# A change to a kernel

A Trainium2 kernel in Tile. Each change is traced through the code before it is run; then its result is given, and at the end why.

## The inputs

From the reference program:

~~~python
kernel_name = 'mk_flamingo_gated_d2_seqx_r2_5f9576'
~~~

The reference program's inputs, by name, type and shape:

~~~text
x: float32 [8, 100, 512]
ctx_1024: float32 [8, 722, 512]
mask_BxS2_ik0: int32 [8, 722]
g_xattn: float32 [2]
g_ffn: float32 [2]
L0_xattn_Wq: float32 [512, 512]
L0_xattn_bq: float32 [512]
L0_xattn_Wk: float32 [512, 512]
L0_xattn_bk: float32 [512]
L0_xattn_Wv: float32 [512, 512]
L0_xattn_bv: float32 [512]
L0_ffn_w1_w: float32 [2048, 512]
L0_ffn_w1_s: float32 [2048]
L0_ffn_w2_w: float32 [2048, 512]
L0_ffn_w2_s: float32 [2048]
L0_ffn_h1_w: float32 [2048, 2048]
L0_ffn_h1_s: float32 [2048]
L0_ffn_h2_w: float32 [2048, 2048]
L0_ffn_h2_s: float32 [2048]
L0_ffn_w3_w: float32 [512, 2048]
L0_ffn_w3_s: float32 [512]
L1_xattn_Wq: float32 [512, 512]
L1_xattn_bq: float32 [512]
L1_xattn_Wk: float32 [512, 512]
L1_xattn_bk: float32 [512]
L1_xattn_Wv: float32 [512, 512]
L1_xattn_bv: float32 [512]
L1_xattn_Wo: float32 [512, 512]
L1_xattn_bo: float32 [512]
L1_ffn_w_gate: float32 [2048, 512]
L1_ffn_w_up: float32 [2048, 512]
L1_ffn_w_down: float32 [512, 2048]
~~~

## The kernel

This version passes the check below.

~~~python
import math
from contextlib import ExitStack
import concourse.bass as bass
import concourse.tile as tile
from concourse import mybir
from concourse._compat import with_exitstack
from concourse.masks import make_identity
F32 = mybir.dt.float32
F32R = mybir.dt.float32r
BF16 = mybir.dt.bfloat16
FP8 = mybir.dt.float8e4
I32 = mybir.dt.int32
U16 = mybir.dt.uint16
AF = mybir.ActivationFunctionType
ALU = mybir.AluOpType
AX = mybir.AxisListType
PSUM = bass.MemoryType.PSUM
ET = mybir.EngineType
ORDERED = {ET.PE, ET.DVE, ET.Activation, ET.Pool, ET.SP}
B, S, D = 8, 100, 512
SK = 722
H, W = 16, 32
T = B * S
P = 128
KC = D // P
HID = 2048
HC = HID // P
HALF = SK // 2
NK = 6
PARTS = ([(0, 384), (384, 338)], [(0, 242), (242, 240), (482, 240)])
KEYS = (
    [(c * P, min(P, SK - c * P)) for c in range(NK)],
    [(0, 122)] + [(122 + c * 120, 120) for c in range(NK - 1)],
)
TH, BH = T // 2, B // 2
EPS = 1e-5
MASK_C = 10000.0
MAGIC = 12582912.0
LOWEST = -3.0e38
HIGH = 1.0 - 2.0**-13
LEAP = 4096.0
MM = 1.0 / 600
def flow(tc: tile.TileContext, a: dict, out: bass.AP, verdict):
    nc = tc.nc
    short = verdict is not None
    top = ExitStack()
    top.enter_context(tc.manual_schedule(engines=ORDERED))
    def pool(es, name, bufs=1, side="left", **kw):
        name = name if short else name + "_all"
        return es.enter_context(
            tc.tile_pool(name=name, bufs=bufs, side=side, reuse_waits="tile", **kw)
        )
    const = pool(top, "const")
    small = pool(top, "small", 4)
    rows = pool(top, "rows", 2)
    kv_even = pool(top, "kv_even")
    wts = pool(top, "wts")
    xts = pool(top, "xts")
    ps_sc = pool(top, "ps_sc", 4, space=PSUM)
    ps_p = pool(top, "ps_p", 2, space=PSUM)
    ps_t = pool(top, "ps_t", 2, space=PSUM)
    rooms = {}
    def load(name, shape, tag, home=const, src=None):
        t = home.tile(shape, F32, tag=tag, name=tag)
        nc.sync.dma_start(t, a[name] if src is None else src)
        return t
    def room(shape, name, dtype=F32):
        return wts.tile(shape, dtype, tag="w", name=name, bufs=3)
    def more_room(shape, name, dtype=F32):
        return rooms["more"].tile(shape, dtype, tag="w", name=name)
    def half_room(shape, name, dtype=F32):
        return wts.tile(shape, dtype, tag="half", name=name, bufs=2)
    def weights(src, shape, name):
        t = room(shape, name)
        nc.sync.dma_start(t, src)
        return t
    def in_halves(src, name):
        chunks = []
        for h in range(2):
            t = half_room([P, KC // 2, D], name)
            nc.sync.dma_start(t, src[:, h * KC // 2 : (h + 1) * KC // 2, :])
            chunks += [t[:, c, :] for c in range(KC // 2)]
        return chunks
    def four(tag, dtype=F32):
        return [xts.tile([P, TH], dtype, tag=f"{tag}{c}", name=f"{tag}{c}") for c in range(KC)]
    state = {"fill": iter(()), "owed": 0.0, "pace": 1.0, "spare": iter(())}
    def take(us):
        state["owed"] += us * state["pace"]
        while state["owed"] > 0:
            spent = next(state["fill"], None)
            if spent is None:
                state["owed"] = 0.0
                return
            state["owed"] -= spent
    def refill(made, pace=1.0):
        state["fill"] = made
        state["pace"] = pace
        state["owed"] = 0.0
    mv = const.tile([S, B, 2], F32, tag="mv", name="mv")
    def ln_stats(b):
        st = small.tile([S, 6], F32, tag="st", name="st")
        nc.vector.bn_stats(st, x[:, b, :])
        nc.vector.bn_aggr(mv[:, b, :], st)
    def ln_root(b0, b1, by_scalar=False):
        n = b1 - b0
        v = small.tile([S, n], F32, tag="ln_v", name="ln_v")
        nc.vector.tensor_scalar_add(v, mv[:, b0:b1, 1], EPS)
        r = small.tile([S, n], F32, tag="ln_r", name="ln_r")
        if by_scalar:
            nc.scalar.activation(r, v, AF.Sqrt)
            nc.vector.reciprocal(r, r)
        else:
            nc.gpsimd.tensor_tensor(r, v, root[:, :n], ALU.pow)
        return v, r
    def ln_rstd(v, r):
        n = v.shape[1]
        u = small.tile([S, n], F32, tag="ln_u", name="ln_u")
        nc.vector.tensor_mul(u, r, r)
        nc.vector.tensor_mul(u, u, v)
        nc.vector.tensor_scalar(u, u, -0.5, 1.5, ALU.mult, ALU.add)
        rstd = small.tile([S, n], F32, tag="ln_rstd", name="ln_rstd")
        nc.vector.tensor_mul(rstd, r, u)
        return rstd
    def ln_apply(dst, b, rstd):
        nc.vector.tensor_scalar(dst, x[:, b, :], mv[:, b, 0:1], rstd, ALU.subtract, ALU.mult)
    def ln_turned(h, by_scalar):
        rstd = ln_rstd(*ln_root(h * BH, (h + 1) * BH, by_scalar))
        def normal(i):
            xn = rows.tile([S, D], F32, tag="row", name="xn")
            ln_apply(xn, h * BH + i, rstd[:, i : i + 1])
            return xn
        xn = normal(0)
        yield None, None
        for i in range(BH):
            pt = ps_t.tile([P, KC, S], F32, tag="pst", name="ps_xn")
            for c in range(KC):
                nc.tensor.transpose(pt[:, c, :], xn[:, c * P : (c + 1) * P], ident[:S, :S])
            if i + 1 < BH:
                xn = normal(i + 1)
            yield slice(i * S, (i + 1) * S), pt
    ctx_tiles = {}
    def load_ctx(i, part):
        k0, kn = PARTS[i // B][part]
        t = rooms["ctx"].tile([P, KC, PARTS[0][0][1]], F32, tag="ctxT", name=f"ctxT{i}_{part}")
        nc.sync.dma_start(t[:, :, :kn], a["ctxT"][i % B][:, :, k0 : k0 + kn])
        ctx_tiles[i, part] = t
    def split_ctx(i, part, idle=False):
        k0, kn = PARTS[1][part]
        sets = [
            rooms["ctx"].tile([P, KC, PARTS[1][0][1]], F32R, tag=t, name=t, bufs=2)
            for t in ("ctx_h", "ctx_l", "ctx_d")
        ]
        engine = nc.vector if idle else nc.gpsimd
        for half in range(2):
            cs = slice(half * KC // 2, (half + 1) * KC // 2)
            raw = rooms["ctx"].tile([P, KC // 2, PARTS[1][0][1]], F32, tag="ctx_raw", name="ctx_raw")
            nc.sync.dma_start(raw[:, :, :kn], a["ctxT"][i % B][:, cs, k0 : k0 + kn])
            xh, xl, xd = (t[:, cs, :kn] for t in sets)
            if idle:
                nc.scalar.activation(xh, raw[:, :, :kn], AF.Copy, scale=HIGH)
            else:
                nc.gpsimd.tensor_scalar_mul(xh, raw[:, :, :kn], HIGH)
            engine.tensor_sub(xl, raw[:, :, :kn], xh.bitcast(F32))
            if idle:
                nc.scalar.activation(xl, xl.bitcast(F32), AF.Copy, scale=LEAP)
            else:
                nc.gpsimd.tensor_scalar_mul(xl, xl.bitcast(F32), LEAP)
            engine.tensor_sub(xd, xh.bitcast(F32), xl.bitcast(F32))
        ctx_tiles[i, part] = sets
    def split_weights(src, rooms3, name):
        raws = []
        for half in range(2):
            raw = half_room([P, KC // 2, D], name)
            nc.sync.dma_start(raw, src[:, half * KC // 2 : (half + 1) * KC // 2, :])
            raws.append(raw)
        sets = []
        yield sets
        halves = [slice(half * KC // 2, (half + 1) * KC // 2) for half in range(2)]
        sets += [home([P, KC, D], f"{name}_{t}", F32R) for home, t in zip(rooms3, "gm")]
        g, m = sets
        for cs, raw in zip(halves, raws):
            nc.scalar.activation(g[:, cs, :], raw, AF.Copy, scale=HIGH)
        for cs, raw in zip(halves, raws):
            nc.vector.tensor_sub(m[:, cs, :], raw, g[:, cs, :].bitcast(F32))
        yield sets
        d = rooms3[2]([P, KC, D], f"{name}_d", F32R)
        for cs in halves:
            nc.vector.scalar_tensor_tensor(
                d[:, cs, :], m[:, cs, :].bitcast(F32), -LEAP, g[:, cs, :].bitcast(F32), ALU.mult, ALU.add
            )
        sets.append(d)
        yield sets
    def three_passes(ps, n, xs, ws, key_cols, out_cols, keys_move):
        for col, which in ((0, (0, 1)), (256, (2,))):
            for c in range(KC):
                for k in which:
                    x, w = xs[k][:, c, key_cols], ws[k][:, c, out_cols]
                    nc.tensor.matmul(
                        ps[:, col : col + n],
                        w if keys_move else x,
                        x if keys_move else w,
                        start=(c == 0 and k == which[0]),
                        stop=(c == KC - 1 and k == which[-1]),
                    )
                    if (col, c) != (256, KC - 1):
                        yield n / 2400 + 0.016
    def projections(i, wk, wv, bk, more):
        home = rooms["kv_odd"] if i % 2 else kv_even
        layer = i // B
        kT = home.tile([P, KC, SK], F32, tag="kT", name=f"kT{i}")
        v = [home.tile([P, NK, D // 2], F32, tag=f"v{h}", name=f"v{h}_{i}") for h in range(2)]
        if more and not layer:
            load_ctx(i + 1, 0)
        def make_split():
            for part, (k0, kn) in enumerate(PARTS[1]):
                xs = ctx_tiles.pop((i, part))
                if part < 2:
                    split_ctx(i, part + 1)
                elif more:
                    split_ctx(i + 1, 0)
                for oc in range(KC):
                    ps = ps_p.tile([P, 512], F32, tag="ps", name="ps_k")
                    rows_of = slice(oc * P, (oc + 1) * P)
                    yield from three_passes(ps, kn, xs, wk, slice(0, kn), rows_of, True)
                    dst = kT[:, oc, k0 : k0 + kn]
                    nc.scalar.activation(
                        dst, ps[:, :kn], AF.Identity, scale=1.0 + 1.0 / LEAP, bias=bk[:, oc : oc + 1]
                    )
                    nc.vector.scalar_tensor_tensor(
                        dst, ps[:, 256 : 256 + kn], -1.0 / LEAP, dst, ALU.mult, ALU.add
                    )
                    yield kn / 2400 + 0.016
                for half in range(2):
                    cols = slice(half * 256, (half + 1) * 256)
                    for kc, (r0, rn) in enumerate(KEYS[1]):
                        if not k0 <= r0 < k0 + kn:
                            continue
                        ps = ps_p.tile([P, 512], F32, tag="ps", name="ps_v")
                        keys = slice(r0 - k0, r0 - k0 + rn)
                        yield from three_passes(ps[:rn], 256, xs, wv, keys, cols, False)
                        dst = v[half][:rn, kc, :]
                        nc.scalar.activation(dst, ps[:rn, :256], AF.Copy, scale=1.0 + 1.0 / LEAP)
                        nc.vector.scalar_tensor_tensor(
                            dst, ps[:rn, 256:], -1.0 / LEAP, dst, ALU.mult, ALU.add
                        )
                        yield 256 / 2400 + 0.016
        def make():
            for part, (k0, kn) in enumerate(PARTS[layer]):
                cT = ctx_tiles.pop((i, part))
                for oc in range(KC):
                    ps = ps_p.tile([P, 512], F32, tag="ps", name="ps_k")
                    for c in range(KC):
                        nc.tensor.matmul(
                            ps[:, :kn],
                            wk[:, c, oc * P : (oc + 1) * P],
                            cT[:, c, :kn],
                            start=(c == 0),
                            stop=(c == KC - 1),
                        )
                        if c == KC - 1:
                            nc.scalar.activation(
                                kT[:, oc, k0 : k0 + kn],
                                ps[:, :kn],
                                AF.Identity,
                                bias=bk[:, oc : oc + 1],
                            )
                        yield kn * MM
                for kc, (r0, rn) in enumerate(KEYS[layer]):
                    if not k0 <= r0 < k0 + kn:
                        continue
                    ps = ps_p.tile([P, 512], F32, tag="ps", name="ps_v")
                    for c in range(KC):
                        nc.tensor.matmul(
                            ps[:rn, :],
                            cT[:, c, r0 - k0 : r0 - k0 + rn],
                            wv[:, c, :],
                            start=(c == 0),
                            stop=(c == KC - 1),
                        )
                        if c == KC - 1:
                            nc.vector.tensor_copy(v[0][:rn, kc, :], ps[:rn, :256])
                            nc.vector.tensor_copy(v[1][:rn, kc, :], ps[:rn, 256:])
                        yield D * MM
                if more and part == 0:
                    load_ctx(i + 1, 1)
        return kT, v, (make_split if i > B else make)()
    def queries(h, wq, bq, xT, dst, by_scalar=False):
        for cols, pt in ln_turned(h, by_scalar):
            if pt is not None:
                for c in range(KC):
                    if c % 2:
                        nc.scalar.copy(xT[c][:, cols], pt[:, c, :])
                    else:
                        nc.vector.tensor_copy(xT[c][:, cols], pt[:, c, :])
            yield
        for oc in range(KC):
            ps = ps_t.tile([P, 512], F32, tag="pst", name="ps_q")
            for c in range(KC):
                nc.tensor.matmul(
                    ps[:, :TH],
                    wq[c][:, oc * P : (oc + 1) * P],
                    xT[c],
                    start=(c == 0),
                    stop=(c == KC - 1),
                )
            nc.vector.tensor_scalar(
                dst[oc], ps[:, :TH], bq[:, oc : oc + 1], 1.0 / math.sqrt(W), ALU.add, ALU.mult
            )
            yield
    def turned_room():
        return [
            rooms["pT"].tile([P, TH], F32, tag="pT", name="xT", bufs=6) for _ in range(KC)
        ]
    def attention(layer, kv, follow, qT, bias_of, between, wo, bv, bo, pick):
        gate = tg[:S, layer : layer + 1]
        def scores(b, oc, h, kT, bias, ps, m2):
            cols = slice(h * HALF, (h + 1) * HALF)
            q0 = b % BH * S
            sc = []
            for j in range(4):
                rs = slice(j * W, (j + 1) * W)
                t = ps_sc.tile([P, 512], F32, tag="sc", name="sc")
                nc.tensor.matmul(
                    t[:S, :HALF],
                    qT[b // BH][oc][rs, q0 : q0 + S],
                    kT[rs, oc, cols],
                    start=True,
                    stop=True,
                )
                sc.append(t)
            for j in range(4):
                nc.vector.tensor_tensor_reduce(
                    ps[j][:, cols],
                    sc[j][:S, :HALF],
                    bias[:, cols],
                    1.0,
                    LOWEST,
                    ALU.add,
                    ALU.max,
                    m2[:, j, h : h + 1],
                )
        def exponents(oc, ps, m2, sums):
            negm = small.tile([S, 4], F32, tag="negm", name="negm")
            nc.vector.reduce_max(negm, m2, axis=AX.X, negate=True)
            yield
            for j in range(4):
                nc.scalar.activation(
                    ps[j],
                    ps[j],
                    AF.Exp,
                    bias=negm[:, j : j + 1],
                    accum_out=sums[:, 4 * oc + j : 4 * oc + j + 1],
                )
                yield
        def turn(ps, c, vector):
            k0, kn = KEYS[layer][c]
            bank = ps_t.tile([P, 512], F32, tag="pst", name="ps_pT")
            pt = bank[:, : 4 * S].rearrange("p (j s) -> p j s", j=4)
            for j in range(4):
                nc.tensor.transpose(pt[:kn, j, :], ps[j][:, k0 : k0 + kn], ident[:S, :S])
            sb = rooms["pT"].tile([P, 4, S], F32, tag="pT", name="pT", bufs=6)
            if vector and c % 2 == 0:
                nc.vector.tensor_copy(sb[:kn], pt[:kn])
            else:
                nc.scalar.copy(sb[:kn], pt[:kn])
            return sb, bank[:, 4 * S : 5 * S]
        def values(oc, v, pT, o, oT):
            for c, (k0, kn) in enumerate(KEYS[layer]):
                for j in range(4):
                    cols = slice((4 * oc % 8 + j) * W, (4 * oc % 8 + j + 1) * W)
                    nc.tensor.matmul(
                        o[j * W : (j + 1) * W, :],
                        v[oc // 2][:kn, c, cols],
                        pT[c][:kn, j, :],
                        start=(c == 0),
                        stop=(c == NK - 1),
                    )
            nc.vector.tensor_copy(oT[:, oc, :], o)
        def finish(b, oT, sums):
            rinv = small.tile([S, H], F32, tag="rinv", name="rinv")
            nc.vector.reciprocal(rinv, sums)
            yield
            if wo is None:
                pt = ps_t.tile([P, 512], F32, tag="pst", name="ps_ob")
                for c in range(KC):
                    nc.tensor.transpose(pt[:S, c * P : (c + 1) * P], oT[:, c, :], ident)
                yield
                t = rows.tile([S, D], F32, tag="row", name="t")
                nc.vector.tensor_tensor(
                    t.rearrange("s (h w) -> s h w", h=H),
                    pt[:S, :].rearrange("s (h w) -> s h w", h=H),
                    rinv.unsqueeze(2).to_broadcast([S, H, W]),
                    ALU.mult,
                )
                nc.vector.tensor_add(t, t, bv)
            else:
                pr = ps_t.tile([P, 512], F32, tag="pst", name="ps_rT")
                nc.tensor.transpose(pr[:H, :S], rinv, ident[:S, :S])
                yield
                rT = small.tile([H, S], F32, tag="rT", name="rT")
                nc.vector.tensor_copy(rT, pr[:H, :S])
                yield
                pt = ps_t.tile([P, KC, S], F32, tag="pst", name="ps_r")
                for c in range(KC):
                    nc.tensor.matmul(pt[:, c, :], pick[c // 2][:, c % 2, :, :], rT, start=True, stop=True)
                yield
                nc.vector.tensor_mul(oT, oT, pt)
                yield
                ps = ps_t.tile([P, 512], F32, tag="pst", name="ps_wo")
                for c in range(KC):
                    nc.tensor.matmul(
                        ps[:S, :], oT[:, c, :], wo[c], start=(c == 0), stop=(c == KC - 1)
                    )
                yield
                t = rows.tile([S, D], F32, tag="row", name="t")
                nc.vector.tensor_add(t, ps[:S, :], bo)
            yield
            nc.vector.scalar_tensor_tensor(x[:, b, :], t, gate, x[:, b, :], ALU.mult, ALU.add)
            ln_stats(b)
        held = None
        exps = ending = iter(())
        def settle():
            b0, oc0, v0, ps0, oT0, sums0 = held
            vector = layer == 0 or b0 < B - 1
            dealt = (1, 4) if layer and 0 < b0 < B - 1 else (0, 2, 4)
            got = []
            for c in range(NK):
                got.append(turn(ps0, c, vector))
                take(0.74)
                if c in dealt:
                    next(exps, None)
                next(state["spare"], None)
            values(oc0, v0, [g[0] for g in got], got[NK - 2][1], oT0)
            if oc0 < KC - 1:
                return iter(())
            end = finish(b0, oT0, sums0)
            next(end)
            return end
        nxt = kv
        for b in range(B):
            for _ in state["fill"]:
                pass
            kT, v = nxt[:2]
            nxt = follow(b)
            refill(nxt[2], 0.88 if layer and b < B - 1 else 1.0)
            bias = bias_of(b)
            sums = small.tile([S, H], F32, tag="sums", name="sums")
            if layer:
                oT = xts.tile([P, KC, S], F32, tag=f"xc{2 + b % 2}", name="oT")
            else:
                oT = rooms["oT"].tile([P, KC, S], F32, tag="oT", name="oT")
            for oc in range(KC):
                ps = [rooms["p"].tile([S, SK], F32, tag="p", name="p") for _ in range(4)]
                m2 = small.tile([S, 4, 2], F32, tag="m2", name="m2")
                scores(b, oc, 0, kT, bias, ps, m2)
                for i in range(5):
                    next(exps, None)
                    take(0.66)
                    if i:
                        next(ending, None)
                for _ in exps:
                    pass
                scores(b, oc, 1, kT, bias, ps, m2)
                exps = exponents(oc, ps, m2, sums)
                for _ in range(3):
                    take(0.73)
                    next(ending, None)
                for _ in ending:
                    pass
                next(exps)
                between(b, oc)
                if held is not None:
                    ending = settle()
                held = (b, oc, v, ps, oT, sums)
        def last():
            for _ in exps:
                yield
            take(1.5)
            for _ in settle():
                yield
        return last()
    WT = F32R if short else F32
    COST = TH / 2400 * (1 if short else 4) + 0.016
    def block(src, shape, name):
        w = room(shape, name, WT)
        nc.gpsimd.dma_start(w, src)
        return w
    def split(two, cols, src):
        if short:
            nc.scalar.copy(two[0][:, cols], src)
            nc.vector.tensor_sub(two[1][:, cols], src, two[0][:, cols].bitcast(F32))
        else:
            nc.scalar.copy(two[0][:, cols], src)
    HI_LO = (("xa", "xc"), ("xb", "xa")) if short else (("xa",), ("xb",))
    def normalised(h, tags, by_scalar=False):
        xs = list(zip(*[four(t, WT) for t in tags]))
        for cols, pt in ln_turned(h, by_scalar):
            if pt is not None:
                for c in range(KC):
                    split(xs[c], cols, pt[:, c, :])
            yield xs
    def product(acc, w, ins):
        for c, two in enumerate(ins):
            for k, part in enumerate(two):
                nc.tensor.matmul(
                    acc[:, :TH],
                    w[:, c, :],
                    part,
                    start=(c == 0 and k == 0),
                    stop=(c == len(ins) - 1 and k == len(two) - 1),
                )
                if (c, k) < (len(ins) - 1, len(two) - 1):
                    yield COST
    def feed_forward(hf, xs, sets, work, hooks):
        everything = slice(0, TH)
        def parts(home, oc):
            tags = ("hi", "lo") if short else ("hi",)
            return [
                home(oc).tile([P, TH], WT, tag=f"{t}{oc}", name=f"{t}{oc}") for t in tags
            ]
        h = []
        for op in range(HC // 2):
            w = block(a["w12"][op], [P, 2, 2, KC, P], "w12")
            next(work[0], None)
            for j in range(2):
                oc = 2 * op + j
                acc = []
                for m in range(2):
                    acc.append(ps_sc.tile([P, 512], F32, tag="sc", name="ps_h"))
                    yield from product(acc[m], w[:, m, j, :, :], xs)
                    if m == 0:
                        g = homes[1, 0].tile([P, TH], F32, tag="g", name="g", bufs=2)
                        nc.scalar.activation(
                            g, acc[0][:, :TH], AF.Silu, scale=scales["w1_s"][:, oc : oc + 1]
                        )
                        yield COST
                nc.vector.scalar_tensor_tensor(
                    g, acc[1][:, :TH], scales["w2_s"][:, oc : oc + 1], g, ALU.mult, ALU.mult
                )
                two = parts(sets[0], oc)
                split(two, everything, g)
                h.append(two)
                yield COST
        for _ in work[0]:
            pass
        for layer, m in enumerate(("h1", "h2")):
            outs = []
            for oc in range(HC):
                w = block(a[m + "_w"][oc], [P, HC, P], m)
                acc = ps_sc.tile([P, 512], F32, tag="sc", name="ps_h")
                yield from product(acc, w, h)
                g = homes[1, 0].tile([P, TH], F32, tag="g", name="g", bufs=2)
                nc.scalar.activation(
                    g, acc[:, :TH], AF.Gelu, scale=scales[m + "_s"][:, oc : oc + 1]
                )
                two = parts(sets[1 + layer], oc)
                split(two, everything, g)
                outs.append(two)
                for _ in range(1 if layer or oc % 2 else 2):
                    next(work[1 + layer], None)
                yield COST
            h = outs
            for _ in work[1 + layer]:
                pass
        hooks[0]()
        yT = four("xc")
        acc = [ps_sc.tile([P, 512], F32, tag="sc", name="ps_w3") for _ in range(KC)]
        for q in range(HC // KC):
            w = block(a["w3_w"][q], [P, KC, D], "w3")
            if q == HC // KC - 1:
                hooks[1]()
            for oc in range(KC):
                cols = slice(oc * P, (oc + 1) * P)
                for c in range(KC):
                    for k, part in enumerate(h[q * KC + c]):
                        first = q == 0 and c == 0 and k == 0
                        last = q * KC + c == HC - 1 and k == len(h[0]) - 1
                        nc.tensor.matmul(
                            acc[oc][:, :TH], w[:, c, cols], part, start=first, stop=last
                        )
                        yield COST
                if q == HC // KC - 1:
                    nc.scalar.activation(
                        yT[oc], acc[oc][:, :TH], AF.Identity, scale=s3g[:, oc : oc + 1]
                    )
        hooks[2]()
        for i in range(BH):
            pt = ps_t.tile([P, 512], F32, tag="pst", name="ps_y")
            for oc in range(KC):
                nc.tensor.transpose(
                    pt[:S, oc * P : (oc + 1) * P], yT[oc][:, i * S : (i + 1) * S], ident
                )
            yield 0.34
            b = hf * BH + i
            nc.vector.tensor_add(x[:, b, :], x[:, b, :], pt[:S, :])
            ln_stats(b)
        hooks[3]()
    def inspections():
        blocks = [a["w12"][i].rearrange("p a b c d -> p (a b c d)") for i in range(HC // 2)]
        blocks += [a[m][i].rearrange("p a b -> p (a b)") for m in ("h1_w", "h2_w") for i in range(HC)]
        blocks += [a["w3_w"][i].rearrange("p a b -> p (a b)") for i in range(HC // KC)]
        n = HID // 2
        blocks = [src[:, h * n : (h + 1) * n] for src in blocks for h in range(2)]
        home = rooms["seen"]
        seen = home.tile([P, n], I32, tag="seen", name="seen")
        part = home.tile([P, n], I32, tag="part", name="part")
        nc.gpsimd.memset(seen, 0)
        def fetch(src):
            w = home.tile([P, n], F32, tag="w_seen", name="w_seen", bufs=2)
            nc.gpsimd.dma_start(w, src)
            return w
        w_next = fetch(blocks[0])
        for i in range(len(blocks)):
            w = w_next
            if i + 1 < len(blocks):
                w_next = fetch(blocks[i + 1])
            low = w.bitcast(U16).rearrange("p (n two) -> p n two", two=2)[:, :, 0]
            nc.gpsimd.tensor_copy(part, low)
            nc.gpsimd.tensor_tensor(seen, seen, part, ALU.add)
            yield
        worst = small.tile([P, 1], F32, tag="worst", name="worst")
        nc.vector.reduce_max(worst, seen, axis=AX.X)
        pt = ps_t.tile([P, 512], F32, tag="pst", name="ps_seen")
        nc.tensor.transpose(pt[:1, :P], worst, ident)
        most = small.tile([1, 1], F32, tag="most", name="most")
        nc.vector.reduce_max(most, pt[:1, :P], axis=AX.X)
        nc.vector.tensor_scalar_min(verdict, most, 1.0)
        yield
    quant = {}
    NAMES = ("w_gate", "w_up", "w_down")
    def mean_weights():
        for name in NAMES:
            sums = small.tile([P, 8], F32, tag="w_sums", name="w_sums")
            for i in range(8):
                w = half_room([P, HID // 2], name)
                cols = slice(i % 2 * HID // 2, (i % 2 + 1) * HID // 2)
                nc.sync.dma_start(w, a[name][i // 2][:, cols])
                nc.scalar.activation(w, w, AF.Abs, accum_out=sums[:, i : i + 1])
                yield
            row = small.tile([P, 1], F32, tag="w_row", name="w_row")
            nc.vector.reduce_sum(row, sums, axis=AX.X)
            tot = ps_t.tile([P, 512], F32, tag="pst", name="ps_mean")
            nc.tensor.matmul(tot[:, 0:1], ones, row, start=True, stop=True)
            mean = const.tile([P, 1], F32, tag=name + "_m", name=name + "_m")
            nc.vector.tensor_scalar(mean, tot[:, 0:1], 1.0 / (D * HID), 1e-5, ALU.mult, ALU.max)
            inv = const.tile([P, 1], F32, tag=name + "_i", name=name + "_i")
            nc.vector.reciprocal(inv, mean)
            quant[name] = mean, inv
        mg, mu, md = (quant[name][0] for name in NAMES)
        k = [const.tile([P, 1], F32, tag=f"q_k{i}", name=f"q_k{i}") for i in range(3)]
        nc.vector.tensor_scalar_mul(k[0], mg, 0.5 / 127.0)
        nc.vector.tensor_scalar(k[1], mu, k[0], 1.0 / 127.0, ALU.mult, ALU.mult)
        nc.vector.tensor_scalar(k[2], md, tg[:, 3:4], 1.0 / 127.0, ALU.mult, ALU.mult)
        quant["k"] = k
    dram = top.enter_context(
        tc.tile_pool(name="dram" if short else "dram_all", bufs=1, space=bass.MemoryType.DRAM)
    )
    def quantise_weights():
        pieces = [(name, i) for name in NAMES for i in range(8)]
        for name in NAMES:
            quant[name] += (dram.tile([P, 4, HID], FP8, tag=name, name=name + "_dram"),)
        def fetch(name, i):
            w = half_room([P, HID // 2], name)
            cols = slice(i % 2 * HID // 2, (i % 2 + 1) * HID // 2)
            nc.sync.dma_start(w, a[name][i // 2][:, cols])
            return w, cols
        ahead = fetch(*pieces[0])
        yield
        for k, (name, i) in enumerate(pieces):
            w, cols = ahead
            if k + 1 < len(pieces):
                ahead = fetch(*pieces[k + 1])
            nc.vector.tensor_scalar(w, w, quant[name][1], MAGIC, ALU.mult, ALU.add)
            nc.vector.tensor_scalar(w, w, MAGIC, -1.0, ALU.subtract, ALU.max)
            t = rows.tile([P, HID // 2], FP8, tag="row", name="w_small")
            nc.vector.tensor_scalar(t, w, 1.0, None, ALU.min, saturate=False)
            nc.sync.dma_start(quant[name][2][:, i // 2, cols], t)
            yield
    def fetch_quantised():
        for name in NAMES:
            t = more_room([P, 4, HID], name + "_q", FP8)
            nc.sync.dma_start(t, quant[name][2])
            quant[name] = quant[name][:2] + (t,)
    factors = const.tile([S, B, 3], F32, tag="factors", name="factors")
    turned_rows, roots = {}, {}
    def token_roots(b0, b1):
        v, r = ln_root(b0, b1)
        for b in range(b0, b1):
            roots[b] = v[:, b - b0 : b - b0 + 1], r[:, b - b0 : b - b0 + 1]
    def quantised_token_rows(b):
        k = quant["k"]
        rstd = ln_rstd(*roots[b])
        yield
        xn = rows.tile([S, D], F32, tag="row", name="xn4")
        ln_apply(xn, b, rstd)
        yield
        am = small.tile([S, 1], F32, tag="q_am", name="q_am")
        nc.vector.reduce_max(am, xn, axis=AX.X, apply_absolute_value=True)
        nc.vector.tensor_scalar_max(am, am, 1e-5)
        yield
        s = small.tile([S, 1], F32, tag="q_s", name="q_s")
        nc.vector.reciprocal(s, am)
        nc.vector.tensor_scalar_mul(s, s, 127.0)
        nc.vector.tensor_scalar(xn, xn, s, MAGIC, ALU.mult, ALU.add)
        yield
        xq = rows.tile([S, D], BF16, tag="xq", name="xq", bufs=1)
        nc.vector.tensor_scalar(xq, xn, MAGIC, 127.0, ALU.subtract, ALU.min)
        yield
        f = factors[:, b, :]
        nc.vector.tensor_mul(f[:, 0:1], am, k[0][:S])
        nc.vector.tensor_scalar(f[:, 1:2], am, am, k[1][:S], ALU.mult, ALU.mult)
        nc.vector.tensor_scalar_mul(f[:, 2:3], f[:, 1:2], 127.0)
        turned_rows[b] = xq
    def turn_token_rows(b):
        xq = turned_rows[b]
        pt = ps_t.tile([P, 8, S], BF16, tag="pst", name="ps_xq")
        for c in range(KC):
            nc.tensor.transpose(pt[:, c, :], xq[:, c * P : (c + 1) * P], ident_bf[:S, :S])
        if b % 2 == 0:
            turned_rows["pair"] = xts.tile([P, 2, KC, S], BF16, tag=f"xb{b // 2}", name="xqT")
        turned_rows[b] = turned_rows["pair"][:, b % 2]
        nc.scalar.copy(turned_rows[b], pt[:, :KC, :])
    def hidden_rows(b):
        xqT = turned_rows[b]
        h = room([S, HID], "hid")
        m4 = small.tile([S, 4], F32, tag="q_m4", name="q_m4")
        for oc in range(HID // 512):
            cols = slice(oc * 512, (oc + 1) * 512)
            acc = []
            for name, home, tag in (("w_gate", ps_sc, "sc"), ("w_up", ps_p, "ps")):
                ps = home.tile([P, 512], F32, tag=tag, name="ps_gu")
                acc.append(ps)
                for c in range(KC):
                    nc.tensor.matmul(
                        ps[:S, :],
                        xqT[:, c, :],
                        quant[name][2][:, c, cols],
                        start=(c == 0),
                        stop=(c == KC - 1),
                    )
                    if c < KC - 1:
                        yield STEP
                if len(acc) == 1:
                    g = rows.tile([S, 512], F32, tag="row", name="g4")
                    nc.scalar.activation(g, ps[:S, :], AF.Tanh, scale=factors[:, b, 0:1])
                    yield STEP
            nc.vector.scalar_tensor_tensor(g, g, 1.0, acc[0][:S, :], ALU.add, ALU.mult)
            nc.vector.tensor_mul(h[:, cols], g, acc[1][:S, :])
            nc.vector.reduce_max(
                m4[:, oc : oc + 1], h[:, cols], axis=AX.X, apply_absolute_value=True
            )
            yield STEP
        return h, m4
    STEP = D / 2400 + 0.002
    def quantised_hidden(b, h, m4, engine):
        am = small.tile([S, 1], F32, tag="q_am", name="q_am")
        nc.vector.reduce_max(am, m4, axis=AX.X)
        nc.vector.tensor_scalar(am, am, factors[:, b, 1:2], 1e-5, ALU.mult, ALU.max)
        s = small.tile([S, 1], F32, tag="q_s", name="q_s")
        nc.vector.reciprocal(s, am)
        nc.vector.tensor_mul(s, s, factors[:, b, 2:3])
        fd = small.tile([S, 1], F32, tag="fd", name="fd")
        nc.vector.tensor_mul(fd, am, quant["k"][2][:S])
        hq = rooms["q2"].tile([S, HID], BF16, tag="hq", name="hq", bufs=2)
        engine.tensor_scalar(h, h, s, MAGIC, ALU.mult, ALU.add)
        engine.tensor_scalar(hq, h, MAGIC, None, ALU.subtract)
        return hq, fd
    def down_rows(b, hq, fd):
        hqT = rooms["q2"].tile([P, HC, S], BF16, tag="hqT", name="hqT", bufs=2)
        for q in range(2):
            pt = ps_t.tile([P, 8, S], BF16, tag="pst", name="ps_hq")
            for c in range(8):
                k = q * 8 + c
                nc.tensor.transpose(pt[:, c, :], hq[:, k * P : (k + 1) * P], ident_bf[:S, :S])
            nc.scalar.copy(hqT[:, q * 8 : (q + 1) * 8, :], pt)
            yield 0.5
        ps = ps_p.tile([P, 512], F32, tag="ps", name="ps_down")
        for c in range(HC):
            nc.tensor.matmul(
                ps[:S, :],
                hqT[:, c, :],
                quant["w_down"][2][:, c // KC, (c % KC) * D : (c % KC + 1) * D],
                start=(c == 0),
                stop=(c == HC - 1),
            )
            if c < HC - 1:
                yield STEP
        y = rows.tile([S, D], F32, tag="row", name="y4")
        nc.vector.scalar_tensor_tensor(y, ps[:S, :], fd, x[:, b, :], ALU.mult, ALU.add)
        nc.sync.dma_start(out[b], y)
        yield STEP
    def ffn_quantised():
        held = None
        for b in range(B - 1):
            h, m4 = yield from hidden_rows(b)
            now = quantised_hidden(b, h, m4, nc.gpsimd)
            if held is not None:
                yield from down_rows(b - 1, *held)
            held = now
        yield from down_rows(B - 2, *held)
    left, right = ExitStack(), ExitStack()
    if short:
        rooms["seen"] = pool(left, "seen")
    masks = pool(left, "masks", 2)
    rooms["ctx"] = pool(left, "ctx0", 3)
    rooms["kv_odd"] = pool(right, "kv_odd0", side="right")
    rooms["p"] = pool(right, "p0", 8, side="right")
    rooms["pT"] = pool(right, "pT0", side="right")
    rooms["oT"] = pool(right, "oT0", 2, side="right")
    bk = load("L0_bk", [P, KC], "bk0")
    wk = weights(a["L0_Wk"], [P, KC, D], "wk0")
    load_ctx(0, 0)
    wv = weights(a["L0_Wv"], [P, KC, D], "wv0")
    x = const.tile([S, B, D], F32, tag="x", name="x")
    nc.sync.dma_start(x[:, :BH], a["x"][:, :BH])
    wq = in_halves(a["L0_Wq"], "wq0")
    load_ctx(0, 1)
    nc.sync.dma_start(x[:, BH:], a["x"][:, BH:])
    bq = load("L0_bq", [P, KC], "bq0")
    bv = load(None, [S, D], "brow", const, a["L0_bv"].partition_broadcast(S))
    gates = const.tile([P, 4], F32, tag="gates", name="gates")
    nc.sync.dma_start(gates[:, 0:2], a["g_xattn"].partition_broadcast(P))
    nc.sync.dma_start(gates[:, 2:4], a["g_ffn"].partition_broadcast(P))
    ident = const.tile([P, P], F32, tag="ident", name="ident")
    make_identity(nc, ident)
    ident_bf = const.tile([P, P], BF16, tag="ident_bf", name="ident_bf")
    nc.vector.tensor_copy(ident_bf, ident)
    ones = const.tile([P, P], F32, tag="ones", name="ones")
    nc.vector.memset(ones, 1.0)
    zero = const.tile([S, 1], F32, tag="zero", name="zero")
    nc.vector.memset(zero, 0.0)
    root = const.tile([S, BH], F32, tag="root", name="root")
    nc.vector.memset(root, -0.5)
    tg = const.tile([P, 4], F32, tag="tg", name="tg")
    def mask_bias(b):
        mf = masks.tile([S, SK], F32, tag="mask", name="mask")
        mi = mf.bitcast(I32)
        nc.sync.dma_start(mi, a["mask"][b : b + 1, :].partition_broadcast(S))
        nc.vector.tensor_copy(mf, mi)
        mm = small.tile([S, 1], F32, tag="mask_m", name="mask_m")
        nc.vector.reduce_max(mm, mf, axis=AX.X)
        nc.vector.tensor_scalar(mf, mf, mm, MASK_C, ALU.subtract, ALU.mult)
        return mf
    inspected = inspections() if short else iter(())
    biases = {}
    kv = projections(0, wk, wv, bk, True)
    refill(kv[2])
    qT = [four("xa"), four("xb")]
    for b in range(BH):
        ln_stats(b)
    made = queries(0, wq, bq, turned_room(), qT[0])
    next(made)
    take(19.5)
    for i, _ in enumerate(made):
        take(1.1)
        if i >= BH:
            ln_stats(i)
    made = queries(1, wq, bq, turned_room(), qT[1])
    next(made)
    take(2.2)
    for _ in made:
        take(1.1)
    nc.scalar.activation(tg, gates, AF.Tanh)
    biases[0] = mask_bias(0)
    wk1 = weights(a["L1_Wk"], [P, KC, D], "wk1")
    bk1 = load("L1_bk", [P, KC], "bk1")
    later = {}
    def follow0(b):
        if b + 1 < B:
            return projections(b + 1, wk, wv, bk, True)
        load_ctx(B, 2)
        later["kv"] = projections(B, wk1, later["wv"], bk1, False)
        return later["kv"]
    entering = iter(())
    def between0(b, oc):
        nonlocal entering
        for _ in range(3):
            next(inspected, None)
        if oc == 1 and b + 1 < B:
            biases[b + 1] = mask_bias(b + 1)
        if (b, oc) == (B - 2, KC - 1):
            later["wv"] = weights(a["L1_Wv"], [P, KC, D], "wv1")
            entering = normalised(0, HI_LO[0])
        if (b, oc) >= (B - 2, KC - 1):
            later["xs"] = next(entering)
    ending = attention(0, kv, follow0, qT, lambda b: biases[b], between0, None, bv, None, None)
    for _ in inspected:
        pass
    for _ in state["fill"]:
        pass
    left.close()
    scales = {k: load(k, [P, HC], k) for k in ("w1_s", "w2_s", "h1_s", "h2_s")}
    s3g = load(None, [P, KC], "s3", const, a["w3_s"].rearrange("o (c p) -> p (o c)", p=P))
    nc.vector.tensor_scalar_mul(s3g, s3g, tg[:, 2:3])
    homes = {(1, 0): pool(left, "hidden1a")}
    def home_1(oc):
        return homes[1, 2 * oc // HC]
    def home_2(oc):
        return homes[2, 0]
    def nothing():
        pass
    def second_tokens():
        for later["xs"] in normalised(1, HI_LO[1], True):
            yield
    quantising = quantise_weights()
    def beside_second():
        tokens = second_tokens()
        for i in range(HC):
            if i % 3 == 0:
                next(tokens, None)
            next(quantising)
            yield
        for _ in tokens:
            pass
    refill(
        feed_forward(
            0,
            later["xs"],
            (home_1, home_2, home_1),
            (iter(()), mean_weights(), beside_second()),
            [nothing] * 4,
        )
    )
    for _ in ending:
        take(1.1)
    right.close()
    homes[1, 1] = pool(left, "hidden1b")
    homes[2, 0] = pool(right, "hidden2", side="right")
    for _ in state["fill"]:
        pass
    second = {}
    def second_queries():
        wq = in_halves(a["L1_Wq"], "wq1")
        bq = load("L1_bq", [P, KC], "bq1")
        second["bq"] = bq
        second["qT"] = [four("xb")]
        yield from queries(0, wq, bq, four("xc"), second["qT"][0], True)
    def keys_ahead():
        second["wk"] = split_weights(a["L1_Wk"], [more_room] * 3, "wk1")
        next(second["wk"])
        yield
    def make_room():
        left.close()
        rooms["more"] = pool(left, "more", 3)
        rooms["ctx"] = pool(ctx1, "ctx1")
        for sets in second["wk"]:
            second["wk"] = sets
        split_ctx(B + 1, 0, True)
        second["wv"] = split_weights(a["L1_Wv"], [room] * 3, "wv1")
        next(second["wv"])
    def make_values():
        next(second["wv"])
    def make_more_room():
        right.close()
        rooms["kv_odd"] = pool(right, "kv_odd1", side="right")
        rooms["p"] = pool(right, "p1", 8, side="right")
        rooms["pT"] = pool(right, "pT1", side="right")
    def end_values():
        for sets in second["wv"]:
            second["wv"] = sets
    ctx1 = ExitStack()
    refill(
        feed_forward(
            1,
            later["xs"],
            (home_2, home_1, home_2),
            (quantising, second_queries(), keys_ahead()),
            [make_room, make_values, make_more_room, end_values],
        )
    )
    for _ in state["fill"]:
        pass
    second["wq"] = in_halves(a["L1_Wq"], "wq1")
    wo = []
    bo = load(None, [S, D], "brow", const, a["L1_bo"].partition_broadcast(S))
    pick = []
    def output_bias():
        for g in range(2):
            t = xts.tile([H, 2, 4, W], F32, tag=f"xc{g}", name="pick")
            nc.vector.tensor_copy(
                t,
                ident[:H, g * 8 : (g + 1) * 8]
                .rearrange("p (c j) -> p c j", c=2)
                .unsqueeze(3)
                .to_broadcast([H, 2, 4, W]),
            )
            pick.append(t)
        bv = rows.tile([S, D], F32, tag="row", name="bv1")
        nc.sync.dma_start(bv, a["L1_bv"].partition_broadcast(S))
        wo.extend(in_halves(a["L1_Wo"], "wo1"))
        yield
        pt = ps_t.tile([P, KC, S], F32, tag="pst", name="ps_bvT")
        for c in range(KC):
            nc.tensor.transpose(pt[:, c, :], bv[:, c * P : (c + 1) * P], ident[:S, :S])
        bvr = rooms["pT"].tile([P, KC, S], F32, tag="pT", name="bvr", bufs=6)
        nc.vector.tensor_copy(bvr, pt)
        take(0.7)
        ps = ps_t.tile([P, 512], F32, tag="pst", name="ps_bv")
        for c in range(KC):
            nc.tensor.matmul(
                ps[:S, :], bvr[:, c, :], wo[c], start=(c == 0), stop=(c == KC - 1)
            )
        nc.vector.tensor_add(bo, ps[:S, :], bo)
        yield
    def follow1(b):
        if b + 1 < B:
            return projections(B + b + 1, second["wk"], second["wv"], bk1, b + 2 < B)
        ctx1.close()
        rooms["q2"] = pool(left, "q2")
        return None, None, ffn_quantised()
    outputs = output_bias()
    def between1(b, oc):
        if (b, oc) == (0, 0):
            second["qT"].append(four("xa"))
            for _ in queries(1, second["wq"], second["bq"], turned_room(), second["qT"][1]):
                take(0.7)
        if b == 0 and oc < 2:
            next(outputs)
        if (b, oc) == (B - 2, KC - 1):
            fetch_quantised()
        if (b, oc) in rooting:
            token_roots(*rooting[b, oc])
        for _ in state["spare"]:
            pass
        if (b, oc) in turning:
            turn_token_rows(turning[b, oc] - 1)
        if (b, oc) in rounding:
            state["spare"] = quantised_token_rows(rounding[b, oc])
    rooting = {(3, 3): (0, 3), (4, 1): (3, 4), (5, 1): (4, 5), (6, 1): (5, 6), (7, 1): (6, 7)}
    rounding = {(4, 0): 0, (4, 2): 1, (5, 0): 2, (5, 2): 3, (6, 0): 4, (6, 2): 5, (7, 2): 6}
    turning = {(4, 2): 1, (5, 0): 2, (5, 2): 3, (6, 0): 4, (6, 2): 5, (7, 0): 6, (7, 3): 7}
    ending = attention(
        1,
        later["kv"],
        follow1,
        second["qT"],
        lambda b: zero.to_broadcast([S, SK]),
        between1,
        wo,
        None,
        bo,
        pick,
    )
    for _ in ending:
        take(1.1)
    token_roots(B - 1, B)
    for _ in quantised_token_rows(B - 1):
        take(0.8)
    turn_token_rows(B - 1)
    take(1.2)
    made = hidden_rows(B - 1)
    while True:
        try:
            next(made)
            take(0.1)
        except StopIteration as end:
            h, m4 = end.value
            break
    hq, fd = quantised_hidden(B - 1, h, m4, nc.vector)
    for _ in state["fill"]:
        pass
    for _ in down_rows(B - 1, hq, fd):
        pass
    for es in (left, right, top):
        es.close()
@with_exitstack
def flamingo_gated(ctx: ExitStack, tc: tile.TileContext, a: dict, out: bass.AP):
    nc = tc.nc
    keep = ctx.enter_context(tc.tile_pool(name="verdict", bufs=1))
    verdict = keep.tile([1, 1], I32, tag="verdict", name="verdict")
    flow(tc, a, out, verdict)
    general = nc.values_load(verdict[0:1, 0:1], min_val=0, max_val=1)
    with tc.If(general == 1):
        flow(tc, a, out, None)
def _layout(i):
    import numpy as np
    def square(w):
        return w.T.reshape(KC, P, D).transpose(1, 0, 2)
    def column(v):
        return v.reshape(-1, P).T
    def row(v):
        return v.reshape(1, -1)
    def paired(w):
        return w.reshape(HC // 2, 2, P, KC, P).transpose(0, 4, 1, 3, 2)
    def hidden(w):
        return w.reshape(HC, P, HC, P).transpose(0, 3, 2, 1)
    def back(w):
        return w.T.reshape(HC // KC, KC, P, D).transpose(0, 2, 1, 3)
    r = {
        "x": i["x"].transpose(1, 0, 2),
        "ctxT": i["ctx_1024"].transpose(0, 2, 1).reshape(B, KC, P, SK).transpose(0, 2, 1, 3),
        "mask": i["mask_BxS2_ik0"],
        "g_xattn": row(i["g_xattn"]),
        "g_ffn": row(i["g_ffn"]),
        "w12": np.stack([paired(i["L0_ffn_w1_w"]), paired(i["L0_ffn_w2_w"])], axis=2),
        "h1_w": hidden(i["L0_ffn_h1_w"]),
        "h2_w": hidden(i["L0_ffn_h2_w"]),
        "w3_w": back(i["L0_ffn_w3_w"]),
        "w3_s": row(i["L0_ffn_w3_s"]),
        "L1_Wo": square(i["L1_xattn_Wo"]),
        "L1_bo": row(i["L1_xattn_bo"]),
        "w_gate": i["L1_ffn_w_gate"].T.reshape(KC, P, HID),
        "w_up": i["L1_ffn_w_up"].T.reshape(KC, P, HID),
        "w_down": back(i["L1_ffn_w_down"]).reshape(HC // KC, P, HID),
    }
    for k in ("w1_s", "w2_s", "h1_s", "h2_s"):
        r[k] = column(i["L0_ffn_" + k])
    for layer in ("L0", "L1"):
        for k in "qkv":
            r[f"{layer}_W{k}"] = square(i[f"{layer}_xattn_W{k}"])
        r[f"{layer}_bq"] = column(i[f"{layer}_xattn_bq"])
        r[f"{layer}_bk"] = column(i[f"{layer}_xattn_bk"])
        r[f"{layer}_bv"] = row(i[f"{layer}_xattn_bv"])
    return {k: np.ascontiguousarray(v) for k, v in r.items()}
def kernel(**inputs):
    import concourse.bacc as _bacc
    import numpy as np
    from concourse.bass_utils import run_bass_kernel_spmd as _run
    laid = _layout({k: np.asarray(v) for k, v in inputs.items()})
    nc = _bacc.Bacc("TRN2", target_bir_lowering=False, num_devices=1)
    arrays, args = {}, {}
    for name, v in laid.items():
        arrays[f"in_{name}"] = v
        args[name] = nc.dram_tensor(
            f"in_{name}", v.shape, mybir.dt.from_np(v.dtype), kind="ExternalInput"
        ).ap()
    out = nc.dram_tensor("out_0", (B, S, D), F32, kind="ExternalOutput").ap()
    with tile.TileContext(nc) as tc:
        flamingo_gated(tc, args, out)
    r = _run(nc, [arrays], core_ids=[0])
    return r.results[0]["out_0"]
~~~

## The check

Each version is built for the chip and then run in the instruction-level simulator with its race detector on. The run must end, and the outputs must be finite and agree with the reference within bounds. A version can fail by a data race, a semaphore race, a deadlock, NaN or inf, wrong values, a read of memory that it has not written, or a refusal by the build. The simulator fills memory that was never written with NaN and refuses most reads of bytes that still belong to an earlier tile. Tile gives a tile its slot at its first write; tiles of one tag take their slots in the order in which the code first writes them, while other ready work may be reordered; a deadlock over slots is found when the kernel is built.

## Change 1, to the kernel above

~~~diff
--- before.py
+++ after.py
@@ -359,7 +359,7 @@
             for j in range(4):
                 nc.tensor.transpose(pt[:kn, j, :], ps[j][:, k0 : k0 + kn], ident[:S, :S])
             sb = rooms["pT"].tile([P, 4, S], F32, tag="pT", name="pT", bufs=6)
-            if vector and c % 2 == 0:
+            if vector and c % 2:
                 nc.vector.tensor_copy(sb[:kn], pt[:kn])
             else:
                 nc.scalar.copy(sb[:kn], pt[:kn])
@@ -422,7 +422,7 @@
         def settle():
             b0, oc0, v0, ps0, oT0, sums0 = held
             vector = layer == 0 or b0 < B - 1
-            dealt = (1, 4) if layer and 0 < b0 < B - 1 else (0, 2, 4)
+            dealt = (0, 4) if vector else (0, 2, 4)
             got = []
             for c in range(NK):
                 got.append(turn(ps0, c, vector))
~~~

### Trace

1. The diff, hunk by hunk.
- Hunk 1, `turn`: `c % 2 == 0` becomes `c % 2`. With `vector` true, VectorE now copies chunks 1, 3, 5 from `pt` (tag "pst", `ps_t`, 2 slots) to `sb` (tag "pT", 6 slots), and ScalarE copies chunks 0, 2, 4.
- Hunk 2, `settle`: `dealt` becomes (0, 4) when `vector` is true, else (0, 2, 4). This moves the points where `next(exps, None)` emits ScalarE Exp instructions on tag "p" tiles and `sums`.

2. Operands of hunk 1. Both copies move `pt[:kn]` to `sb[:kn]`, fp32, shape [kn, 4, 100]. In layer 0, kn is 128 for c = 0..4 and 722 − 640 = 82 for c = 5, now on VectorE. In layer 1, kn is 122 and then 120. Every pattern starts at partition 0, has one PSUM input and writes SBUF. The Trainium skill, page "PSUM — Partial Sum Buffer", states that VectorE and ScalarE both read PSUM. Exactly one branch writes `sb` on each call, so `values` reads `pT[c][:kn]` fully written.

3. Does the swap create a bank conflict with `values`? The accumulator is `got[NK - 2][1]`, columns 400..499 of chunk 4's `bank`.
- TensorE writes pt columns 0..399 of that bank, the copy reads them, `values` writes 400..499, and `nc.vector.tensor_copy(oT[:, oc, :], o)` reads them.
- Before the change VectorE read chunk 4 and then `o`. Now ScalarE reads chunk 4 and VectorE reads `o`.
- The same page states that two engines on one bank and quadrant collide even on disjoint columns, reads included.
- The first `values` matmul (c = 0) reads `pT[0]` and `v`, not `pT[4]`, so its order against the copy of chunk 4 is not a data edge. All these accesses are views of one tile, `bank`, and Tile serialises different-engine pairs on one bank within a tensor. The copy is traced before `values`, so the matmul waits for it whichever engine copies.
- The VectorE read of `o` follows the c = 5 matmuls. The c = 4 matmuls read `pT[4]`, which ScalarE's copy wrote, and the skill states that matmuls complete in program order. ScalarE's read is therefore complete before VectorE's begins.

4. Slots of "pst". There are two slots, and the chunks take them in the order of their first writes. Chunk 2's transposes wait for a slot freed by a copy that was emitted earlier in program order. Chunk 4 holds its slot until `o` is copied, and chunk 5 needs only the other slot, freed by a copy emitted before chunk 5's transposes. Filler from `take` uses `ps_p`/`ps_sc` in the projections. Hunk 1 leaves the allocation sequence untouched.

5. Hunk 2, counting `exps`. The generator has five yields: one after `negm`, consumed by `next(exps)`, then one per Exp j = 0..3.
- Layer 0: `settle` emitted three Exps, now two (j = 0 after c = 0, j = 1 after c = 4).
- Layer 1, b0 = 0: likewise three to two.
- Layer 1, b0 = 1..6: (1, 4) becomes (0, 4), still two.
- Layer 1, b0 = 7: `vector` is false, so (0, 2, 4) as before.

6. Are the deferred Exps emitted before their readers? In the next oc trip, `for i in range(5): next(exps, None)` emits j = 2 and j = 3, and `for _ in exps: pass` drains the rest before `exps` is rebound. That trip's `settle` then transposes those `ps` tiles. On the first trip `held` is None, and all four Exps are emitted on trip two. On the last trip, `last()` opens with `for _ in exps: yield` before `settle()`. Layer 0's final settle (`vector` true) finds `exps` exhausted, and `next(exps, None)` does nothing.

7. `sums`. `finish` begins with `reciprocal(rinv, sums)` inside the settle for (b0, 3), during trip (b0+1, 0). The Exps of (b0, 3) were drained earlier in that trip, so all 16 columns are written. Tag "sums" has 4 slots.

8. Lifetimes in `small` and "p". Where `settle` goes from three Exps to two, `negm` now lives until Exp 3, at i = 1 instead of i = 0 of the next trip. The next `negm` is written after the drain, with 4 slots available. For "p" (8 slots), trip n+1's `scores` takes the slots of trip n−1, whose last readers are the transposes in trip n's settle. Exp timing does not alter that.

9. Deadlock under the ordered schedule? ScalarE order is now copy c0, Exp0, copy c2, copy c4, Exp1. Each Exp waits on VectorE's `tensor_tensor_reduce` and `negm`, both emitted before `settle`. VectorE's copies of c1, c3, c5 wait on transposes, which wait on earlier copies. Exp 2 follows `scores(..., 0, ...)` of the next trip, which touches other "p" tiles. Every wait points backwards in program order, so no cycle forms.

10. Weighing. No arithmetic, shape or allocation changes, and both copies are fp32 to fp32. The riskiest new access is ScalarE reading chunk 4's bank, which also holds `o`. It is closed by Tile's same-tile bank ordering and by the chain through `pT[c][:kn, j, :]` at c = 4. The forecast is a pass.

Verdict before the run: it passes the check (chance of passing: 93 in 100).

### Result

The version deadlocked.

~~~text
DeadlockException: Deadlock detected!
Tile w_gate_5661 (needed by I-5662, InstDMACopy from kernel.py::637) is waiting for a slot of tag 'half' of pool 'wts' (bufs=2); all of that tag's slots are held by w_gate_5614, w_gate_5617.
Tile w12_5138 (needed by I-5139, InstDMACopy from kernel.py::486) is waiting for a slot of tag 'w' of pool 'wts' (bufs=3); all of that tag's slots are held by w12_5064, wk1_451, wv1_4323.
Tile v1_8_4428 (needed by I-4557, InstTensorCopy from kernel.py::282) is waiting for a slot of tag 'v1' of pool 'kv_even' (bufs=1); all of that tag's slots are held by v1_6_3254.
If the tiles on a line above must be live at the same time, raise bufs= for their tag or give some of them another tag.
  line 1128, in kernel: with tile.TileContext(nc) as tc:
~~~

## Trying a fix

The fault is on the third tile line. Tile v1_8 wants the one kv_even slot of v1_6, last read by values for (6, 3) in trip (7, 0). projections(8) has layer 1 and kn = 242, so its first value copies follow 19 yields: 16 * 242/600 + 3 * 512/600 = 9.01. At pace 1.0 the takes reach 8.45 after chunk 3 and 9.19 after chunk 4. I-4557 thus enters VectorE's fixed order before chunk 5's turn. The line `if vector and c % 2:` puts chunk 5's copy behind it, while values needs that copy to free v1_6: a cycle. The w_gate and w12 waits are likely downstream. A repair can keep that write after values; slower fill keeps both hunks whole.

~~~diff
--- before.py
+++ after.py
@@ -443,5 +443,5 @@
             kT, v = nxt[:2]
             nxt = follow(b)
-            refill(nxt[2], 0.88 if layer and b < B - 1 else 1.0)
+            refill(nxt[2], 0.88 if bool(layer) != (b == B - 1) else 1.0)
             bias = bias_of(b)
             sums = small.tile([S, H], F32, tag="sums", name="sums")
~~~

At pace 0.88 trip (7, 0) of layer 0 asks for 9.93 * 0.88 = 8.74, below 9.01, so v1_8 is first written after values. Other layer 0 trips need 10.24 for the keys alone; layer 1 reaches v1 only at about 9.91 against 8.74. Paces elsewhere are unchanged. The unfinished projection work is drained before left.close(). The remaining risk is another forward wait over slots that this one hid, which seems small. Chance of passing: 88 in 100.

The patched version passed the check.

The run confirms that both hunks pass together once layer 0's last trip asks for less filler; the patched version was not run on a chip. It does not prove the `dealt` hunk alone. The patch cures the fault for the check by pacing, with a margin of 9.01 against 8.74, and adds no wait. Layer 1's first `v1` write comes at about 9.90 (48 * 0.11683 + 35 * 0.12267), not 9.91, which leaves that comparison as it stood. It gives up some filler during the last trip's attention, which the later loop over `state["fill"]` emits instead. The printed code shows no second place to mend.

## Why change 1 failed

The deciding rule is that a wait for a slot follows the last use of the tile that holds it, and that use may be emitted later than the write that waits. `manual_schedule(engines=ORDERED)` keeps each engine's instructions in emission order, so nothing emitted behind such a write on its own engine may be needed by that last use. The Trainium skill, page "PSUM — Partial Sum Buffer", states that VectorE's queue is strict FIFO.

Before the change the same early write stood in VectorE's order, but chunk 5 was odd and ScalarE copied it. `values` could finish, and the write's wait ended.

On a chip. The build stops while the instructions are being ordered, so no program exists and nothing reaches a chip.

The trace in hindsight. Step 9 went wrong: "Every wait points backwards in program order, so no cycle forms." It listed the chunk copies, the Exps and what these wait for, and ignored what `take(0.74)` emits between chunks.

Step 4 dismissed the filler as using "`ps_p`/`ps_sc` in the projections". The projections use only `ps_p` in PSUM, and they also put VectorE writes into the one-slot `v0`/`v1` tags.

No step paced the filler of layer 0's b = 7, where `PARTS[layer]` switches from 384 to 242 keys. Summing the yields would have shown it: for b < 7 the key matmuls alone cost more than the 9.93 asked before `values` in trip (b, 0), so no `v` copy precedes that call. Step 10 called ScalarE's read of chunk 4's bank the riskiest new access; the one that closed the cycle was chunk 5's copy on VectorE. The `dealt` hunk, which steps 5 to 8 examined, plays no part in this cycle, and the patched version keeps it.

To carry over. When a copy moves to another engine in a kernel with ordered queues and paced filler, count which filler instructions land ahead of it on that engine, on every trip where the filler's sizes differ. Check whether any of them waits for a slot that is released only after the moved copy.
